# A change to a kernel

A Trainium2 kernel in raw Bass. Each change is traced through the code before it is run; then its result is given, and at the end why.

## The inputs

From the reference program:

~~~python
kernel_name = 'mk_lm_tower_d2_tok_ids1024_r4_63945b'
~~~

The reference program's inputs, by name, type and shape:

~~~text
x: int32 [16, 128]
L0_tok_domain_map: int32 [50257]
L0_tok_emb_table: float32 [50257, 256]
L0_tok_W_exp: float32 [8, 32, 256]
L0_tok_W_proj: float32 [8, 256, 32]
L0_attn_W_dq: float32 [128, 256]
L0_attn_W_uq: float32 [256, 128]
L0_attn_W_dkv: float32 [128, 256]
L0_attn_W_uk: float32 [256, 128]
L0_attn_W_uv: float32 [256, 128]
L0_attn_W_o: float32 [256, 256]
L0_ffn_gate_w: float32 [256, 8]
L0_ffn_gate_b: float32 [8]
L0_ffn_expert_w: float32 [8, 256, 256]
L0_ffn_expert_b: float32 [8, 256]
L1_attn_conv_w: float32 [256, 4]
L1_attn_in_w: float32 [64, 256]
L1_attn_in_b: float32 [64]
L1_attn_dt_w: float32 [16, 256]
L1_attn_dt_b: float32 [16]
L1_attn_tr_w: float32 [64, 16]
L1_attn_out_w: float32 [256, 64]
L1_attn_out_b: float32 [256]
L1_ffn_w_gate: float32 [704, 256]
L1_ffn_w_up: float32 [704, 256]
L1_ffn_w_down: float32 [256, 704]
~~~

## The kernel

This version passes the check below. Parts that the changes do not touch are left out, as marked.

~~~python
import concourse.bass as bass
from concourse import mybir
from contextlib import ExitStack
F32 = mybir.dt.float32
BF16 = mybir.dt.bfloat16
I32 = mybir.dt.int32
ALU = mybir.AluOpType
ACT = mybir.ActivationFunctionType
AX = mybir.AxisListType
SEQS = 16
T = 128
D = 256
KD = D // 128
# ... lines 14 to 19 left out
QUARTERS = 4
# ... lines 21 to 23 left out
STATE = 64
RANK = 16
TAPS = 4
INNER = 704
KI = 6
BLOCK = 16
# ... lines 30 to 32 left out
PAIRS = SEQS // 2
EXPONENT_BITS = 0x7F800000
HALF_BIT = 0x00400000
MAGIC = float(2 ** 22)
WEIGHT_ROUNDINGS = 2
TIE_DOWN = 1.0 + 2.0 ** -22
def tower(nc, ids, domain_map, emb_table, w_expand, w_project, w_dq, w_uqT, w_dq_rows, w_dkv,
          w_uq, w_uk, w_uv, w_oT, gate_w, gate_b, expert_w, expert_b, conv_w, in_wT, in_b, dt_wT,
          dt_b, tr_wT, out_wT, out_b, w_gate, w_up, w_down, out):
    ctx = ExitStack()
    with ctx:
        def sb(name, shape, dt=F32):
            return ctx.enter_context(nc.sbuf_tensor(name, shape, dt))
        def sem(name):
            return ctx.enter_context(nc.semaphore(name))
        def sems(name, count):
            return [sem(f"{name}{k}") for k in range(count)]
        hidden = sb("hidden", [T, SEQS, D])
# ... lines 51 to 55 left out
        ident = sb("ident", [128, 128])
# ... lines 57 to 79 left out
        outw_sb = sb("outw_sb", [STATE + 1, D])
# ... lines 81 to 84 left out
        wguT = sb("wguT", [128, KD, 2 * INNER])
        wdT = sb("wdT", [128, KI, D])
# ... lines 87 to 122 left out
        proj_all = sb("proj_all", [STATE, T, SEQS])
        delta_all = sb("delta_all", [STATE, T + 1, SEQS])
        drive = probs[0:STATE, 0].rearrange("p h q -> p (h q)").rearrange("p (t s) -> p t s", s=SEQS)
        gated_all = probs[0:STATE, 1].rearrange("p h q -> p (h q)").rearrange("p (t s) -> p t s", s=SEQS)
        u_half = sb("u_half", [STATE, SEQS])
        u_tanh = sb("u_tanh", [STATE, SEQS])
        stT = sb("stT", [STATE + 1, 2, T])
        xa, xmag, xq, xqT = n2_tok, y_tok, n3_tok, n2T
        xsc = sb("xsc", [T, 2, 3, D // BLOCK])
        sil, hm = (wgu_tmp[:].rearrange("p k n -> p (k n)")[:, c * 2 * INNER:(c + 1) * 2 * INNER]
                   .rearrange("p (u n) -> p u n", u=2) for c in (0, 1))
        hmag, hq = (wgu_mag[:].rearrange("p k n -> p (k n)")[:, c * 2 * INNER:(c + 1) * 2 * INNER]
                    .rearrange("p (u n) -> p u n", u=2) for c in (0, 1))
        hqT = probsT[:].rearrange("p u h q -> p (u h) q")[:, 0:2 * KI, :].rearrange("p (u k) q -> p u k q", u=2)
# ... lines 137 to 145 stand in the diff
        gathered = sem("gathered")
        stored = sems("stored", 2)
        pool_set = sem("pool_set")
        masks_set = sem("masks_set")
        dve_set = sem("dve_set")
        route_step = sem("route_step")
        prep_pe = sem("prep_pe")
        prep_copied = sem("prep_copied")
        wt_pe = sem("wt_pe")
        wt_copied = sem("wt_copied")
        base_copied = sem("base_copied")
        baseT_done, xT_ready = sem("baseT_done"), sem("xT_ready")
        expand_done, masked = sem("expand_done"), sem("masked")
        maskT_done, eT_ready = sem("maskT_done"), sem("eT_ready")
        proj_done, h1_done = sem("proj_done"), sem("h1_done")
        ln_stats, ln_aggr = sems("ln_stats", 4), sems("ln_aggr", 4)
        ln_eps, ln_rstd, ln_norm = sems("ln_eps", 4), sems("ln_rstd", 4), sems("ln_norm", 4)
        xnT_done, nT_ready = sem("xnT_done"), sem("nT_ready")
        lat_done, lat_ready = sem("lat_done"), sem("lat_ready")
        q_done, q_ready = sem("q_done"), sem("q_ready")
        k_done, k_ready = sem("k_done"), sem("k_ready")
        v_done, v_ready = sem("v_done"), sem("v_ready")
        s_done, s_max, p_ready = sems("s_done", 4), sems("s_max", 4), sems("p_ready", 4)
        pt_done, pt_ready = sems("pt_done", 4), sems("pt_ready", 4)
        y_done, y_rsum, y_scaled, h2_done = sem("y_done"), sem("y_rsum"), sem("y_scaled"), sem("h2_done")
        xn2T_done, n2T_ready = sem("xn2T_done"), sem("n2T_ready")
        gate_done, gate_max, gate_exp = sem("gate_done"), sem("gate_max"), sem("gate_exp")
        gate_step = sems("gate_step", 5)
        w_ready = sem("w_ready")
        wT_done, wT_ready, bias_done = sem("wT_done"), sem("wT_ready"), sem("bias_done")
        moe_done, moe_read = sems("moe_done", 4), sems("moe_read", 4)
        mix_step = sems("mix_step", 2)
        h3_done = sem("h3_done")
        xn3T_done, n3T_ready = sem("xn3T_done"), sem("n3T_ready")
        in_done, p_stored, dt_ready = sem("in_done"), sem("p_stored"), sem("dt_ready")
        delta_done, d_stored = sem("delta_done"), sem("d_stored")
        scan_step = sem("scan_step")
        tanh_done, gated_done, u_ready = sem("tanh_done"), sem("gated_done"), sem("u_ready")
# ... lines 184 to 190 stand in the diff
        block = ctx.enter_context(nc.Block())
        def wait(eng, s, value):
            if isinstance(value, int) and value <= 0:
                return
            eng.wait_ge(s, value)
        def wait_apart(eng, s, value):
            if not isinstance(value, int):
                eng.wait_ge(s, 1)
            eng.wait_ge(s, value)
        def counts(eng, i):
# ... lines 201 to 206 stand in the diff
            if isinstance(i, int):
                return tensor[:, 2 * i + u, :]
            return tensor[:, bass.ds(2 * i + u, 1), :].rearrange("p s d -> p (s d)")
        def over_pairs(eng, body):
            body(-1, front=True, back=False)
            body(0, front=True, back=True)
            with eng.Fori(1, PAIRS - 1) as i:
                body(i, front=True, back=True)
            body(PAIRS - 1, front=False, back=True)
        a_loads = [
# ... lines 217 to 248 left out
        def _(sp):
            sp.dma_start(ids_sb[:], ids).then_inc(ids_loaded, 16)
            for dst, src in b_loads:
                sp.dma_start(dst, src).then_inc(b_weights, 16)
            for dst, src in a_loads:
                sp.dma_start(dst, src).then_inc(a_weights, 16)
            with sp.Fori(0, PAIRS) as i:
                for u in (0, 1):
                    sp.wait_ge(res_ready, 2 * i + u + 1)
                    sp.dma_start(out[bass.ds(2 * i + u, 1), :, :].rearrange("b p n -> p (b n)"),
                                 res[:, u, :]).then_inc(stored[u], 16)
            for u in (0, 1):
                sp.wait_ge(stored[u], 16 * PAIRS)
        @block.gpsimd
        def _(pool):
# ... lines 264 to 271 left out
            pool.memset(ident[:], 1.0).then_inc(pool_set, 1)
# ... lines 273 to 279 left out
            pool.affine_select(out=ident[:], in_=ident[:], compare_op=ALU.is_equal, fill=0.0, base=0,
# ... lines 281 to 285 left out
            pool.wait_ge(gathered, 32 * SEQS)
            def rstd_of(k, u, n):
                pool.wait_ge(ln_aggr[k], n)
                pool.tensor_tensor(rstd[:, k, u, :], meanvar[:, k, u, 1:2], ln_eps_col[:],
                                   ALU.add).then_inc(ln_eps[k], 1)
                pool.wait_ge(ln_eps[k], n)
                pool.tensor_tensor(rstd[:, k, u, :], rstd[:, k, u, :], minus_half[:],
                                   ALU.pow).then_inc(ln_rstd[k], 1)
            def body(i, front, back):
                before, n = counts(pool, i) if back else (None, None)
                fbefore, fn = counts(pool, i + 1) if front else (None, None)
                for u in (0, 1):
                    if front:
                        wait(pool, baseT_done, fbefore)
                        pool.tensor_copy(x_tok[:, u, :], seq(hidden, i + 1, u)).then_inc(base_copied, 1)
                if back:
                    rstd_of(1, 0, n[0])
                if front:
                    rstd_of(0, 0, fn[0])
                    rstd_of(0, 1, fn[1])
                if back:
                    rstd_of(1, 1, n[1])
                    rstd_of(2, 0, n[0])
# ... lines 309 to 332 stand in the diff
            pe.wait_ge(a_weights, 16 * len(a_loads))
            for k in range(KD):
                last = mm(pfront[0][:, 0:LATENT], wuq_sb[:, k, :], wuk_sb[:, k, :],
                          start=(k == 0), stop=(k == KD - 1))
            last.then_inc(prep_pe, 1)
            for k in range(KD):
                last = mm(pback[0][:, 0:D], wuv_sb[:, k, :], woT_sb[:, k, :],
                          start=(k == 0), stop=(k == KD - 1))
            last.then_inc(prep_pe, 1)
            pe.wait_ge(prep_copied, 1)
            mm(pfront[1][:, 0:D], uk_prod[:], wdqr_sb[:], start=True, stop=True).then_inc(prep_pe, 1)
            pe.wait_ge(masks_set, 3)
            def transposes(bank, src, rows=T, chunks=KD):
                for k in range(chunks):
                    last = nc.tensor.transpose(bank[:, k * 128:k * 128 + rows], src[:, k * 128:(k + 1) * 128],
                                               ident[:])
                return last
            def body(i, front, back):
                before, n = counts(pe, i) if back else (None, None)
                fbefore, fn = counts(pe, i + 1) if front else (None, None)
                def scores(u):
                    for g in range(QUARTERS):
                        if u == 0:
                            wait(pe, moe_read[g], before)
# ... lines 357 to 368 left out
                def attend(u):
# ... lines 370 to 379 left out
                    def values_quarter(g):
                        pe.wait_ge(pt_ready[g], n[u])
                        if g == 0:
                            pe.wait_ge(v_ready, n[u])
                            wait(pe, d_stored, before)
# ... lines 385 to 396 left out
                def gate(u):
                    pe.wait_ge(ln_norm[1], n[u])
                    transposes(pback[u], n2_tok[:, u, :]).then_inc(xn2T_done, 1)
# ... lines 400 to 416 left out
                def expert_bias(u):
                    pe.wait_ge(w_ready, n[u])
                    nc.tensor.transpose(pback[u][0:EXPERTS, 0:T], g_w[:, u, :], ident[:]).then_inc(wT_done, 1)
                    pe.wait_ge(wT_ready, n[u])
                    mm(pback[u][:, 0:D], wT[:, u, :], expb_sb[:], start=True, stop=True).then_inc(bias_done, 1)
                def recurrence_inputs(u):
                    pe.wait_ge(ln_norm[2], n[u])
                    transposes(pback[u], n3_tok[:, u, :]).then_inc(xn3T_done, 1)
                    pe.wait_ge(n3T_ready, n[u])
                    now = [(TAPS - 1, k) for k in range(KD)]
                    steps = [now[0]] + [(j, k) for j in range(TAPS - 1) for k in range(KD)] + [now[1]]
# ... lines 428 to 437 left out
                if front:
                    for u in (0, 1):
                        pe.wait_ge(base_copied, fn[u])
                        wait(pe, v_ready, fbefore)
                        transposes(pfront[u], x_tok[:, u, :]).then_inc(baseT_done, 1)
                if back:
                    scores(0)
                if front:
                    for u in (0, 1):
                        pe.wait_ge(xT_ready, fn[u])
# ... lines 448 to 453 left out
                if front:
                    for u in (0, 1):
                        pe.wait_ge(masked, fn[u])
                        transposes(pfront[u], e_tok[:, u, :]).then_inc(maskT_done, 1)
                if back:
                    attend(0)
                if front:
                    for u in (0, 1):
                        pe.wait_ge(eT_ready, fn[u])
# ... lines 463 to 469 left out
                if front:
                    for u in (0, 1):
                        pe.wait_ge(ln_norm[0], fn[u])
                        transposes(pfront[u], n_tok[:, u, :]).then_inc(xnT_done, 1)
# ... lines 474 to 477 left out
                if front:
                    for u in (0, 1):
                        pe.wait_ge(nT_ready, fn[u])
# ... lines 481 to 489 left out
                if front:
                    for u in (0, 1):
                        pe.wait_ge(lat_ready, fn[u])
# ... lines 493 to 499 left out
                if front:
                    for u in (0, 1):
                        pe.wait_ge(q_ready, fn[u])
# ... lines 503 to 509 left out
                if front:
                    for u in (0, 1):
                        pe.wait_ge(k_ready, fn[u])
                        mm(pfront[u][:, 0:D], latT[:, u, 1, :], veff_sb[:], start=True,
# ... lines 514 to 518 left out
            over_pairs(pe, body)
            pe.wait_ge(qh[9], WEIGHT_ROUNDINGS)
            pe.wait_ge(moe_read[3], SEQS)
            n_tiles = 2 * INNER // 128
            job = 0
            for m in range(n_tiles):
                bank = job % QUARTERS
                if job >= QUARTERS:
                    pe.wait_ge(wt_copied, job - QUARTERS + 1)
                for k in range(KD):
                    last = nc.tensor.transpose(pq[:, bank, k * 128:(k + 1) * 128],
                                               wgu_raw[:, m, k * 128:(k + 1) * 128], ident[:])
                last.then_inc(wt_pe, 1)
                job += 1
            for k in range(KI):
                bank = job % QUARTERS
                pe.wait_ge(wt_copied, job - QUARTERS + 1)
                rows = min(128, INNER - 128 * k)
                for m in range(KD):
                    last = nc.tensor.transpose(pq[0:rows, bank, m * 128:(m + 1) * 128],
                                               wd_raw[:, m, k * 128:k * 128 + rows], ident[:])
# ... lines 540 to 592 stand in the diff
                nc.scalar.activation(dst, src, ACT.Copy, **kw).then_inc(s, 1)
            act.wait_ge(prep_pe, 1)
            copy(uk_prod[:], pfront[0][:, 0:LATENT], prep_copied)
            act.wait_ge(prep_pe, 2)
            copy(veff_sb[:], pback[0][:, 0:D], prep_copied)
            act.wait_ge(prep_pe, 3)
            act.wait_ge(dve_set, 2)
            copy(keff_pad[:, :, :, 0:HS],
                 pfront[1][:, 0:D].rearrange("p (g c d) -> p c g d", g=QUARTERS, d=HS), prep_copied)
            def body(i, front, back):
                before, n = counts(act, i) if back else (None, None)
                fbefore, fn = counts(act, i + 1) if front else (None, None)
                def exps(u):
                    for g in range(QUARTERS):
                        act.wait_ge(s_max[g], n[u])
                        if g == 0:
                            wait(act, pt_done[3], before)
                        for j in range(HPQ):
                            h = HPQ * g + j
                            last = nc.scalar.activation(probs[:, u, h, :], pq[:, g, j * T:(j + 1) * T], ACT.Exp,
                                                        bias=neg_max[:, u, h:h + 1])
                        last.then_inc(p_ready[g], 1)
                def probs_out(u, g):
                    act.wait_ge(pt_done[g], n[u])
                    copy(probsT[:, u, HPQ * g:HPQ * (g + 1), :].rearrange("p h q -> p (h q)"),
                         pq[:, g, :], pt_ready[g])
                def gate(u):
                    act.wait_ge(xn2T_done, n[u])
                    copy(n2T[:, u].rearrange("p k t -> p (k t)"), pback[u][:, 0:D], n2T_ready)
# ... lines 622 to 633 left out
                if front:
                    for u in (0, 1):
                        act.wait_ge(baseT_done, fn[u])
# ... lines 637 to 640 left out
                if front:
                    for u in (0, 1):
                        act.wait_ge(maskT_done, fn[u])
# ... lines 644 to 650 left out
                if front:
                    for u in (0, 1):
                        act.wait_ge(xnT_done, fn[u])
                        copy(nT[:, u].rearrange("p k t -> p (k t)"), pfront[u][:, 0:D], nT_ready)
# ... lines 655 to 657 left out
                if front:
                    for u in (0, 1):
                        act.wait_ge(lat_done, fn[u])
                        copy(latT[:, u].rearrange("p k t -> p (k t)"), pfront[u][:, 0:D], lat_ready)
                if back:
                    recurrence_inputs(0)
                    expert_bias(1)
                if front:
                    for u in (0, 1):
                        act.wait_ge(q_done, fn[u])
                        copy(qT[:, u].rearrange("p g t -> p (g t)"), pfront[u][:, :], q_ready, scale=HS ** -0.5)
                    for u in (0, 1):
                        act.wait_ge(k_done, fn[u])
                        copy(kT[:, u].rearrange("p g t -> p (g t)"), pfront[u][:, :], k_ready)
                if back:
                    recurrence_inputs(1)
            over_pairs(act, body)
# ... lines 675 to 735 stand in the diff
            V.memset(n3T[:], 0.0).then_inc(dve_set, 1)
            V.memset(stT[:], 1.0).then_inc(dve_set, 1)
            V.memset(ones_row[:], 1.0).then_inc(dve_set, 1)
            V.memset(delta_all[:, T, :], 0.0).then_inc(dve_set, 1)
            dve.wait_ge(b_weights, 16 * len(b_loads))
# ... lines 741 to 747 stand in the diff
            V.tensor_copy(wuq_pad[:, :, :, 0:HS],
                          wuqT_sb[:].rearrange("p (g c d) -> p c g d", g=QUARTERS, d=HS)).then_inc(dve_set, 1)
            for j in range(TAPS):
                for k in range(KD):
                    if j == TAPS - 1:
                        last = V.scalar_tensor_tensor(out=intap[:, j, k, 0:STATE], in0=inw_sb[:, k, :],
                                                      scalar=convw_sb[:, k, j:j + 1], in1=inw_sb[:, k, :],
                                                      op0=ALU.mult, op1=ALU.add)
                    else:
                        last = V.tensor_scalar(intap[:, j, k, 0:STATE], inw_sb[:, k, :],
                                               convw_sb[:, k, j:j + 1], None, ALU.mult)
            last.then_inc(dve_set, 1)
            dve.wait_ge(gathered, 32 * SEQS)
            dve.wait_ge(pool_set, 5 + DOMAINS)
            V.tensor_copy(dom_f[:], dom_i[:]).then_inc(route_step, 1)
            dve.wait_ge(route_step, 1)
# ... lines 764 to 774 stand in the diff
                                ALU.mult).then_inc(ln_norm[k], 1)
            def body(i, front, back):
                before, n = counts(dve, i) if back else (None, None)
                fbefore, fn = counts(dve, i + 1) if front else (None, None)
                def maxima(u):
                    for g in range(QUARTERS):
                        dve.wait_ge(s_done[g], n[u])
                        V.tensor_reduce(neg_max[:, u, HPQ * g:HPQ * (g + 1)],
                                        pq[:, g, :].rearrange("p (h k) -> p h k", h=HPQ), AX.X, ALU.max,
                                        negate=True).then_inc(s_max[g], 1)
                def probs_out(u, g):
                    dve.wait_ge(pt_done[g], n[u])
                    V.tensor_copy(probsT[:, u, HPQ * g:HPQ * (g + 1), :].rearrange("p h q -> p (h q)"),
                                  pq[:, g, :]).then_inc(pt_ready[g], 1)
                def attention_out(u):
                    yv = pback[u][:, 0:HEADS * (HS + 1)].rearrange("p (h d) -> p h d", h=HEADS)
                    dve.wait_ge(y_done, n[u])
                    V.reciprocal(rsum[:, u, :], yv[:, :, HS]).then_inc(y_rsum, 1)
                    dve.wait_ge(y_rsum, n[u])
                    V.tensor_tensor(y_tok[:, u, :].rearrange("p (h d) -> p h d", h=HEADS), yv[:, :, 0:HS],
                                    rsum[:, u, :].unsqueeze(2).to_broadcast([T, HEADS, HS]),
                                    ALU.mult).then_inc(y_scaled, 1)
                    dve.wait_ge(y_scaled, n[u])
                    V.tensor_tensor(seq(hidden, i, u), seq(hidden, i, u), y_tok[:, u, :], ALU.add).then_inc(h2_done, 1)
                    ln_stat(1, u, n[u], seq(hidden, i, u), h2_done)
                def gate(u):
                    dve.wait_ge(gate_done, n[u])
                    V.tensor_reduce(g_small[:, u, 0:1], pback[u][:, 0:EXPERTS], AX.X, ALU.max,
                                    negate=True).then_inc(gate_max, 1)
                def gate_weights(u):
                    dve.wait_ge(gate_exp, n[u])
                    V.reciprocal(g_small[:, u, 2:3], g_small[:, u, 1:2]).then_inc(gate_step[0], 1)
                    dve.wait_ge(gate_step[0], n[u])
                    V.tensor_scalar(g_prob[:, u, :], g_exp[:, u, :], g_small[:, u, 2:3], None,
                                    ALU.mult).then_inc(gate_step[1], 1)
# ... lines 810 to 814 left out
                    V.scalar_tensor_tensor(out=g_small[:, u, 4:5], in0=g_small[:, u, 3:4], scalar=0.0,
                                           in1=g_small[:, u, 3:4], op0=ALU.is_equal,
                                           op1=ALU.add).then_inc(gate_step[3], 1)
                    dve.wait_ge(gate_step[3], n[u])
                    V.reciprocal(g_small[:, u, 5:6], g_small[:, u, 4:5]).then_inc(gate_step[4], 1)
                    dve.wait_ge(gate_step[4], n[u])
                    V.tensor_scalar(g_w[:, u, :], g_kept[:, u, :], g_small[:, u, 5:6], None,
                                    ALU.mult).then_inc(w_ready, 1)
                def mix(u):
# ... lines 824 to 838 left out
                    dve.wait_ge(moe_read[QUARTERS - 1], n[u])
                    V.tensor_tensor(acc[:, u, :], acc[:, u, :], acc2[:, u, :], ALU.add).then_inc(mix_step[0], 1)
                    dve.wait_ge(bias_done, n[u])
                    dve.wait_ge(mix_step[0], n[u])
                    V.tensor_tensor(acc[:, u, :], pback[u][:, 0:D], acc[:, u, :], ALU.add).then_inc(mix_step[1], 1)
                    dve.wait_ge(mix_step[1], n[u])
                    V.tensor_tensor(seq(hidden, i, u), seq(hidden, i, u), acc[:, u, :], ALU.add).then_inc(h3_done, 1)
# ... lines 846 to 850 left out
                def projected(u):
                    dve.wait_ge(in_done, n[u])
                    V.tensor_scalar(step_major(proj_all, u), pback[u][0:STATE, 0:T], inb_sb[:], None,
                                    ALU.add).then_inc(p_stored, 1)
                def deltas(u):
                    dve.wait_ge(delta_done, n[u])
                    V.tensor_copy(step_major(delta_all, u), pback[u][0:STATE, 0:T]).then_inc(d_stored, 1)
                if back:
                    maxima(0)
                if front:
                    for u in (0, 1):
                        dve.wait_ge(expand_done, fn[u])
                        V.tensor_tensor(e_tok[:, u, :].rearrange("p (n e) -> p n e", n=DOMAINS),
                                        pfront[u][:, 0:D].rearrange("p (n e) -> p n e", n=DOMAINS),
                                        seq(routed, i + 1, u).unsqueeze(2).to_broadcast([T, DOMAINS, EXPAND]),
                                        ALU.mult).then_inc(masked, 1)
# ... lines 867 to 871 left out
                if front:
                    for u in (0, 1):
                        dve.wait_ge(proj_done, fn[u])
                        V.scalar_tensor_tensor(out=seq(hidden, i + 1, u), in0=pfront[u][:, 0:D], scalar=0.1,
                                               in1=seq(hidden, i + 1, u), op0=ALU.mult, op1=ALU.add).then_inc(h1_done, 1)
# ... lines 877 to 897 left out
                if front:
                    for u in (0, 1):
                        dve.wait_ge(v_done, fn[u])
                        V.tensor_copy(v_aug[:, u, :, 0:HS],
                                      pfront[u][:, 0:D].rearrange("p (h d) -> p h d", h=HEADS)).then_inc(v_ready, 1)
# ... lines 903 to 905 left out
            over_pairs(dve, body)
            dve.wait_ge(d_stored, SEQS)
            dve.wait_ge(p_stored, SEQS)
            V.tensor_scalar(u_half[:], delta_all[:, 0, :], 0.5, None, ALU.mult).then_inc(u_ready, 1)
            V.tensor_tensor(drive[:], proj_all[:], delta_all[:, 1:T + 1, :], ALU.add).then_inc(scan_step, 1)
            dve.wait_ge(scan_step, 1)
            V.tensor_scalar(drive[:], drive[:], 0.5, None, ALU.mult).then_inc(scan_step, 1)
            dve.wait_ge(scan_step, 2)
            dve.wait_ge(u_ready, 1)
            for t in range(T):
                dve.wait_ge(tanh_done, t + 1)
                V.scalar_tensor_tensor(out=gated_all[:, t, :], in0=u_tanh[:], scalar=1.0, in1=u_half[:],
                                       op0=ALU.add, op1=ALU.mult).then_inc(gated_done, 1)
                dve.wait_ge(gated_done, t + 1)
                V.scalar_tensor_tensor(out=u_half[:], in0=gated_all[:, t, :], scalar=0.5, in1=drive[:, t, :],
                                       op0=ALU.mult, op1=ALU.add).then_inc(u_ready, 1)
            n_tiles = 2 * INNER // 128
            for job in range(n_tiles + KI):
                bank = job % QUARTERS
                dve.wait_ge(wt_pe, job + 1)
                if job < n_tiles:
                    V.tensor_copy(wguT[:, :, job * 128:(job + 1) * 128],
                                  pq[:, bank, 0:D].rearrange("p (k n) -> p k n", k=KD)).then_inc(wt_copied, 1)
                else:
# ... lines 930 to 977 stand in the diff
    from concourse.bass_utils import run_bass_kernel_spmd
    x = {k: np.asarray(v) for k, v in inputs.items()}
    p = "L0_attn_"
    laid = {
        "ids": x["x"].T,
        "domain_map": x["L0_tok_domain_map"].reshape(-1, 1),
        "emb_table": x["L0_tok_emb_table"],
        "w_expand": x["L0_tok_W_exp"].reshape(DOMAINS * EXPAND, D).T,
        "w_project": x["L0_tok_W_proj"].transpose(0, 2, 1).reshape(DOMAINS * EXPAND, D),
        "w_dq": x[p + "W_dq"].T,
# ... lines 988 to 1016 left out
    args.append(nc.dram_tensor("result", (SEQS, T, D), F32, kind="ExternalOutput").ap())
# ... lines 1018 to 1020 left out
~~~

## The check

Each version is built for the chip and then run in the instruction-level simulator with its race detector on. The run must end, and the outputs must be finite and agree with the reference within bounds. A version can fail by a data race, a semaphore race, a deadlock, NaN or inf, wrong values, a read of memory that it has not written, or a refusal by the build. The simulator fills memory that was never written with NaN and refuses most reads of bytes that still belong to an earlier tile.

## Change 1, to the kernel above

~~~diff
--- before.py
+++ after.py
@@ -137,9 +137,13 @@
         hsc = sb("hsc", [T, 2, 3, INNER // BLOCK])
         res = sb("res", [T, 2, D])
         wsc = sb("wsc", [128, 3, 2 * INNER // 128 * D // BLOCK])
-        pq = ctx.enter_context(nc.psum_tensor("pq", [128, QUARTERS, 512], F32))
-        pback = [ctx.enter_context(nc.psum_tensor(f"pback{u}", [128, 512], F32)) for u in (0, 1)]
-        pfront = [ctx.enter_context(nc.psum_tensor(f"pfront{u}", [128, 512], F32)) for u in (0, 1)]
+        psum = ctx.enter_context(nc.psum_tensor("psum", [128, 8, 512], F32))
+        pq = psum[:, 0:4, :]
+        pback = [psum[:, 4 + u, :] for u in (0, 1)]
+        pfront = [psum[:, 6 + u, :] for u in (0, 1)]
+        pgu = [psum[:, 3 * u:3 * u + 3, :].rearrange("p b n -> p (b n)") for u in (0, 1)]
+        poutp, pxT = psum[:, 6, 0:D], psum[:, 6, D:2 * D]
+        pdown = [psum[:, 7, u * D:(u + 1) * D] for u in (0, 1)]
         ids_loaded = sem("ids_loaded")
         a_weights = sem("a_weights")
         b_weights = sem("b_weights")
@@ -184,7 +188,7 @@
         st_ready, outp_done, h4_done = sem("st_ready"), sem("outp_done"), sem("h4_done")
         qx = sems("qx", 10)
         xqT_done, xqT_ready = sem("xqT_done"), sem("xqT_ready")
-        gu_done, sil_tanh, sil_gate, hm_ready = sem("gu_done"), sem("sil_tanh"), sem("sil_gate"), sem("hm_ready")
+        gu_done, sil_gate, hm_ready = sem("gu_done"), sem("sil_gate"), sem("hm_ready")
         qh = sems("qh", 10)
         hqT_done, hqT_ready = sems("hqT_done", 2), sems("hqT_ready", 2)
         down_done, res_ready = sem("down_done"), sem("res_ready")
@@ -201,6 +205,18 @@
             if isinstance(i, int):
                 return 2 * i, [2 * i + 1, 2 * i + 2]
             return eng.snap(2 * i), [eng.snap(2 * i + 1), eng.snap(2 * i + 2)]
+        def count(eng, i, u, ahead=0):
+            return 2 * i + u + ahead + 1 if isinstance(i, int) else eng.snap(2 * i + (u + ahead + 1))
+        def over_steps(eng, step):
+            step(0, 0, 3)
+            step(0, 1, 3)
+            with eng.Fori(1, PAIRS - 2) as i:
+                step(i, 0, 3)
+                step(i, 1, 3)
+            step(PAIRS - 2, 0, 3)
+            step(PAIRS - 2, 1, 2)
+            step(PAIRS - 1, 0, 1)
+            step(PAIRS - 1, 1, 0)
         def later(eng, n, by):
             return n + by if isinstance(n, int) else eng.snap(n + by)
         def seq(tensor, i, u):
@@ -309,24 +325,40 @@
                     rstd_of(2, 1, n[1])
             over_pairs(pool, body)
             def states(i, u, n):
-                if isinstance(n, int) and n <= 2:
-                    pool.wait_ge(gated_done, T)
                 wait(pool, outp_done, later(pool, n, -2))
                 g, p = ((x[:, :, 2 * i + u] if isinstance(i, int)
                          else x[:, :, bass.ds(2 * i + u, 1)].rearrange("p t s -> p (t s)"))
                         for x in (gated_all, proj_all))
                 pool.tensor_tensor(stT[0:STATE, u, :], g, p, ALU.add).then_inc(st_ready, 1)
-            def c_body(i, front, back):
-                if back:
-                    _, n = counts(pool, i)
-                    if front or not isinstance(i, int) or True:
-                        states(i, 1, n[1])
-                        rstd_of(3, 1, n[1])
-                if front:
-                    _, fn = counts(pool, i + 1)
-                    states(i + 1, 0, fn[0])
-                    rstd_of(3, 0, fn[0])
-            over_pairs(pool, c_body)
+            def rescale(values, scales, dst, given, n):
+                v3, d3 = (x.rearrange("p (b e) -> p b e", e=BLOCK) for x in (values, dst))
+                pool.tensor_tensor(d3, v3, scales.unsqueeze(2).to_broadcast(list(v3.shape)),
+                                   ALU.mult).then_inc(given, 1)
+            def x_rescaled(u, n):
+                pool.wait_ge(qx[8], n)
+                wait(pool, xqT_done, later(pool, n, -2))
+                rescale(xa[:, u, :], xsc[:, u, 1, :], xq[:, u, :], qx[9], n)
+            def h_rescaled(u, n):
+                pool.wait_ge(qh[8], later(pool, n, WEIGHT_ROUNDINGS))
+                wait(pool, hqT_done[1], later(pool, n, -2))
+                rescale(hm[:, u, :], hsc[:, u, 1, :], hq[:, u, :], qh[9], n)
+            pool.wait_ge(gated_done, T)
+            states(0, 0, 1)
+            states(0, 1, 2)
+            rstd_of(3, 0, 1)
+            x_rescaled(0, 1)
+            rstd_of(3, 1, 2)
+            states(1, 0, 3)
+            x_rescaled(1, 2)
+            def step(i, u, left):
+                if left >= 3:
+                    states(i + 1 + u, 1 - u, count(pool, i, u, 3))
+                if left >= 2:
+                    rstd_of(3, u, count(pool, i, u, 2))
+                h_rescaled(u, count(pool, i, u))
+                if left >= 2:
+                    x_rescaled(u, count(pool, i, u, 2))
+            over_steps(pool, step)
         @block.tensor
         def _(pe):
             mm = nc.tensor.matmul
@@ -540,53 +572,54 @@
                 last.then_inc(wt_pe, 1)
                 job += 1
             pe.wait_ge(wt_copied, job)
-            def c_front(u, n):
+            def outp(u, n):
                 pe.wait_ge(st_ready, n)
-                mm(pfront[u][:, 0:D], stT[:, u, :], outw_sb[:], start=True, stop=True).then_inc(outp_done, 1)
+                wait(pe, h4_done, later(pe, n, -1))
+                mm(poutp, stT[:, u, :], outw_sb[:], start=True, stop=True).then_inc(outp_done, 1)
+            def x_transposed(u, n):
                 pe.wait_ge(qx[9], n)
-                transposes(pfront[u], xq[:, u, :]).then_inc(xqT_done, 1)
-            def c_up(u, n):
+                wait(pe, xqT_ready, later(pe, n, -1))
+                transposes(pxT, xq[:, u, :]).then_inc(xqT_done, 1)
+            def gate_up(u, n):
                 pe.wait_ge(xqT_ready, n)
-                wait(pe, hm_ready, later(pe, n, -1))
                 for c in range(3):
                     c0, c1 = c * 512, min((c + 1) * 512, 2 * INNER)
                     for k in range(KD):
-                        last = mm(pq[:, c, 0:c1 - c0], xqT[:, u, k, :], wguT[:, k, c0:c1],
+                        last = mm(pgu[u][:, c0:c1], xqT[:, u, k, :], wguT[:, k, c0:c1],
                                   start=(k == 0), stop=(k == KD - 1))
                 last.then_inc(gu_done, 1)
-            def c_down(u, n):
+            def down(u, n):
                 pe.wait_ge(qh[9], later(pe, n, WEIGHT_ROUNDINGS))
-                wait(pe, hqT_ready[0], later(pe, n, -1))
-                for k in range(4):
-                    last = nc.tensor.transpose(pq[:, 3, k * 128:(k + 1) * 128], hq[:, u, k * 128:(k + 1) * 128],
-                                               ident[:])
-                last.then_inc(hqT_done[0], 1)
-                for k in range(4, KI):
-                    rows = min(128, INNER - 128 * k)
-                    last = nc.tensor.transpose(pback[u][0:rows, (k - 4) * 128:(k - 3) * 128],
-                                               hq[:, u, k * 128:k * 128 + rows], ident[:])
-                last.then_inc(hqT_done[1], 1)
-                pe.wait_ge(hqT_ready[0], n)
-                pe.wait_ge(hqT_ready[1], n)
                 for k in range(KI):
                     rows = min(128, INNER - 128 * k)
-                    last = mm(pback[u][:, 256:256 + D], hqT[0:rows, u, k, :], wdT[0:rows, k, :],
+                    last = nc.tensor.transpose(pgu[u][0:rows, k * 128:(k + 1) * 128],
+                                               hq[:, u, k * 128:k * 128 + rows], ident[:])
+                    if k == 3:
+                        last.then_inc(hqT_done[0], 1)
+                last.then_inc(hqT_done[1], 1)
+                wait(pe, res_ready, later(pe, n, -2))
+                for k in range(KI):
+                    rows = min(128, INNER - 128 * k)
+                    if k in (0, 4):
+                        pe.wait_ge(hqT_ready[k // 4], n)
+                    last = mm(pdown[u], hqT[0:rows, u, k, :], wdT[0:rows, k, :],
                               start=(k == 0), stop=(k == KI - 1))
                 last.then_inc(down_done, 1)
-            def c_body(i, front, back):
-                if back:
-                    _, n = counts(pe, i)
-                    c_front(1, n[1])
-                    c_down(0, n[0])
-                    c_up(1, n[1])
-                if front:
-                    _, fn = counts(pe, i + 1)
-                    c_front(0, fn[0])
-                if back:
-                    c_down(1, n[1])
-                if front:
-                    c_up(0, fn[0])
-            over_pairs(pe, c_body)
+            outp(0, 1)
+            outp(1, 2)
+            x_transposed(0, 1)
+            gate_up(0, 1)
+            x_transposed(1, 2)
+            outp(0, 3)
+            def step(i, u, left):
+                if left >= 1:
+                    gate_up(1 - u, count(pe, i, u, 1))
+                down(u, count(pe, i, u))
+                if left >= 2:
+                    x_transposed(u, count(pe, i, u, 2))
+                if left >= 3:
+                    outp(1 - u, count(pe, i, u, 3))
+            over_steps(pe, step)
         @block.scalar
         def _(act):
             def copy(dst, src, s, **kw):
@@ -675,61 +708,61 @@
             for t in range(T):
                 act.wait_ge(u_ready, t + 1)
                 nc.scalar.activation(u_tanh[:], u_half[:], ACT.Tanh).then_inc(tanh_done, 1)
-            def c_front(u, n):
+            def x_transposed(u, n):
                 act.wait_ge(xqT_done, n)
-                copy(xqT[:, u].rearrange("p k t -> p (k t)"), pfront[u][:, 0:D], xqT_ready)
-            def c_silu(u, n):
+                copy(xqT[:, u].rearrange("p k t -> p (k t)"), pxT, xqT_ready)
+            def silu(u, n):
                 act.wait_ge(gu_done, n)
-                nc.scalar.activation(sil[:, u, :], pq[:, 0:2, :].rearrange("p b n -> p (b n)")[:, 0:INNER],
-                                     ACT.Tanh, scale=0.5).then_inc(sil_tanh, 1)
-            def c_down(u, n):
+                wait(act, hm_ready, later(act, n, -2))
+                nc.scalar.activation(sil[:, u, :], pgu[u][:, 0:INNER], ACT.Silu).then_inc(sil_gate, 1)
+            def h_transposed(u, n):
                 act.wait_ge(hqT_done[0], n)
-                copy(hqT[:, u, 0:4, :].rearrange("p k t -> p (k t)"), pq[:, 3, :], hqT_ready[0])
+                copy(hqT[:, u, 0:4, :].rearrange("p k t -> p (k t)"), pgu[u][:, 0:512], hqT_ready[0])
                 act.wait_ge(hqT_done[1], n)
                 rows = INNER - 128 * (KI - 1)
-                nc.scalar.activation(hqT[:, u, KI - 2, :], pback[u][:, 0:T], ACT.Copy)
-                copy(hqT[0:rows, u, KI - 1, :], pback[u][0:rows, T:2 * T], hqT_ready[1])
-            def c_body(i, front, back):
-                if back:
-                    _, n = counts(act, i)
-                    c_front(1, n[1])
-                    c_down(0, n[0])
-                    c_silu(1, n[1])
-                if front:
-                    _, fn = counts(act, i + 1)
-                    c_front(0, fn[0])
-                if back:
-                    c_down(1, n[1])
-                if front:
-                    c_silu(0, fn[0])
-            over_pairs(act, c_body)
+                nc.scalar.activation(hqT[:, u, KI - 2, :], pgu[u][:, 512:640], ACT.Copy)
+                copy(hqT[0:rows, u, KI - 1, :], pgu[u][0:rows, 640:768], hqT_ready[1])
+            x_transposed(0, 1)
+            silu(0, 1)
+            x_transposed(1, 2)
+            def step(i, u, left):
+                if left >= 1:
+                    silu(1 - u, count(act, i, u, 1))
+                h_transposed(u, count(act, i, u))
+                if left >= 2:
+                    x_transposed(u, count(act, i, u, 2))
+            over_steps(act, step)
         @block.vector
         def _(dve):
             V = nc.vector
-            def fp4(src, tmp, mag, dst, sc, steps, n):
+            def fp4(k, src, tmp, mag, dst, sc, steps, n):
                 s3, t3, d3 = (x.rearrange("p (b e) -> p b e", e=BLOCK) for x in (src, tmp, dst))
-                def per_block(k):
-                    return sc[:, k, :].unsqueeze(2).to_broadcast([s3.shape[0], s3.shape[1], BLOCK])
-                V.tensor_reduce(sc[:, 0, :], s3, AX.X, ALU.max, apply_absolute_value=True).then_inc(steps[0], 1)
-                dve.wait_ge(steps[0], n)
-                V.tensor_scalar(sc[:, 1, :], sc[:, 0, :], 1.0 / 6.0, 1e-12, ALU.mult, ALU.max).then_inc(steps[1], 1)
-                dve.wait_ge(steps[1], n)
-                V.tensor_scalar(sc[:, 0, :], sc[:, 1, :], TIE_DOWN, None, ALU.mult).then_inc(steps[2], 1)
-                dve.wait_ge(steps[2], n)
-                V.reciprocal(sc[:, 2, :], sc[:, 0, :]).then_inc(steps[3], 1)
-                dve.wait_ge(steps[3], n)
-                V.tensor_tensor(t3, s3, per_block(2), ALU.mult).then_inc(steps[4], 1)
-                dve.wait_ge(steps[4], n)
-                V.tensor_scalar(mag.bitcast(I32), tmp.bitcast(I32), EXPONENT_BITS, HALF_BIT,
-                                ALU.bitwise_and, ALU.bitwise_or).then_inc(steps[5], 1)
-                dve.wait_ge(steps[5], n)
-                V.tensor_scalar(mag, mag, 1.5, MAGIC, ALU.max, ALU.mult).then_inc(steps[6], 1)
-                dve.wait_ge(steps[6], n)
-                V.tensor_tensor(tmp, tmp, mag, ALU.add).then_inc(steps[7], 1)
-                dve.wait_ge(steps[7], n)
-                V.tensor_tensor(tmp, tmp, mag, ALU.subtract).then_inc(steps[8], 1)
-                dve.wait_ge(steps[8], n)
-                V.tensor_tensor(d3, t3, per_block(1), ALU.mult).then_inc(steps[9], 1)
+                def per_block(c):
+                    return sc[:, c, :].unsqueeze(2).to_broadcast([s3.shape[0], s3.shape[1], BLOCK])
+                if k > 0:
+                    dve.wait_ge(steps[k - 1], n)
+                if k == 0:
+                    V.tensor_reduce(sc[:, 0, :], s3, AX.X, ALU.max, apply_absolute_value=True).then_inc(steps[0], 1)
+                elif k == 1:
+                    V.tensor_scalar(sc[:, 1, :], sc[:, 0, :], 1.0 / 6.0, 1e-12, ALU.mult,
+                                    ALU.max).then_inc(steps[1], 1)
+                elif k == 2:
+                    V.tensor_scalar(sc[:, 0, :], sc[:, 1, :], TIE_DOWN, None, ALU.mult).then_inc(steps[2], 1)
+                elif k == 3:
+                    V.reciprocal(sc[:, 2, :], sc[:, 0, :]).then_inc(steps[3], 1)
+                elif k == 4:
+                    V.tensor_tensor(t3, s3, per_block(2), ALU.mult).then_inc(steps[4], 1)
+                elif k == 5:
+                    V.tensor_scalar(mag.bitcast(I32), tmp.bitcast(I32), EXPONENT_BITS, HALF_BIT,
+                                    ALU.bitwise_and, ALU.bitwise_or).then_inc(steps[5], 1)
+                elif k == 6:
+                    V.tensor_scalar(mag, mag, 1.5, MAGIC, ALU.max, ALU.mult).then_inc(steps[6], 1)
+                elif k == 7:
+                    V.tensor_tensor(tmp, tmp, mag, ALU.add).then_inc(steps[7], 1)
+                elif k == 8:
+                    V.tensor_tensor(tmp, tmp, mag, ALU.subtract).then_inc(steps[8], 1)
+                else:
+                    V.tensor_tensor(d3, t3, per_block(1), ALU.mult).then_inc(steps[9], 1)
             V.memset(wuq_pad[:], 0.0).then_inc(dve_set, 1)
             V.memset(keff_pad[:], 0.0).then_inc(dve_set, 1)
             V.memset(v_aug[:], 1.0).then_inc(dve_set, 1)
@@ -741,7 +774,8 @@
             for done, raw in ((1, wgu_raw), (2, wd_raw)):
                 width = raw.shape[1] * raw.shape[2]
                 flat, tmp, mag = (x[:].rearrange("p k n -> p (k n)")[:, 0:width] for x in (raw, wgu_tmp, wgu_mag))
-                fp4(flat, tmp, mag, flat, wsc[:, :, 0:width // BLOCK], qh, done)
+                for k in range(10):
+                    fp4(k, flat, tmp, mag, flat, wsc[:, :, 0:width // BLOCK], qh, done)
                 dve.wait_ge(qh[9], done)
             dve.wait_ge(a_weights, 16 * len(a_loads))
             dve.wait_ge(dve_set, 7)
@@ -764,11 +798,15 @@
             V.tensor_tensor(routed[:], dom_f[:].unsqueeze(2).to_broadcast([T, SEQS, DOMAINS]),
                             dom_no[:].unsqueeze(1).to_broadcast([T, SEQS, DOMAINS]), ALU.is_equal).then_inc(route_step, 1)
             dve.wait_ge(route_step, 2)
-            def ln_stat(k, u, n, x, ready):
+            def ln_stats_of(k, u, n, x, ready):
                 wait_apart(dve, ready, n)
                 V.bn_stats(stats[:, k, u, :], x).then_inc(ln_stats[k], 1)
+            def ln_aggregate(k, u, n):
                 wait_apart(dve, ln_stats[k], n)
                 V.bn_aggr(meanvar[:, k, u, :], stats[:, k, u, :]).then_inc(ln_aggr[k], 1)
+            def ln_stat(k, u, n, x, ready):
+                ln_stats_of(k, u, n, x, ready)
+                ln_aggregate(k, u, n)
             def ln_apply(k, u, n, x, dst):
                 dve.wait_ge(ln_rstd[k], n)
                 V.tensor_scalar(dst, x, meanvar[:, k, u, 0:1], rstd[:, k, u, :], ALU.subtract,
@@ -930,48 +968,71 @@
                     k = job - n_tiles
                     rows = min(128, INNER - 128 * k)
                     V.tensor_copy(wdT[0:rows, k, :], pq[0:rows, bank, 0:D]).then_inc(wt_copied, 1)
-            def c_front(i, u, n):
+            def add_outp(i, u, n):
                 dve.wait_ge(outp_done, n)
-                V.tensor_tensor(seq(hidden, i, u), pfront[u][:, 0:D], seq(hidden, i, u), ALU.add).then_inc(h4_done, 1)
-                ln_stat(3, u, n, seq(hidden, i, u), h4_done)
+                V.tensor_tensor(seq(hidden, i, u), poutp, seq(hidden, i, u), ALU.add).then_inc(h4_done, 1)
+            def x_norm(i, u, n):
+                wait(dve, qx[9], later(dve, n, -2))
                 ln_apply(3, u, n, seq(hidden, i, u), xa[:, u, :])
-                dve.wait_ge(ln_norm[3], n)
-                fp4(xa[:, u, :], xa[:, u, :], xmag[:, u, :], xq[:, u, :], xsc[:, u], qx, n)
-            def c_silu(u, n):
-                g = pq[:, 0:2, :].rearrange("p b n -> p (b n)")[:, 0:INNER]
-                y = pq[:, 1:3, :].rearrange("p b n -> p (b n)")[:, INNER - 512:2 * INNER - 512]
-                dve.wait_ge(sil_tanh, n)
-                V.scalar_tensor_tensor(out=sil[:, u, :], in0=sil[:, u, :], scalar=1.0, in1=g,
-                                       op0=ALU.add, op1=ALU.mult).then_inc(sil_gate, 1)
+            def x_fp4(k, u, n):
+                if k == 0:
+                    dve.wait_ge(ln_norm[3], n)
+                fp4(k, xa[:, u, :], xa[:, u, :], xmag[:, u, :], xq[:, u, :], xsc[:, u], qx, n)
+            def h_product(u, n):
                 dve.wait_ge(sil_gate, n)
-                V.scalar_tensor_tensor(out=hm[:, u, :], in0=sil[:, u, :], scalar=0.5, in1=y,
-                                       op0=ALU.mult, op1=ALU.mult).then_inc(hm_ready, 1)
-            def c_quant(u, n):
-                dve.wait_ge(hm_ready, n)
-                fp4(hm[:, u, :], hm[:, u, :], hmag[:, u, :], hq[:, u, :], hsc[:, u], qh,
+                wait(dve, qh[9], later(dve, n, WEIGHT_ROUNDINGS - 2))
+                V.tensor_tensor(hm[:, u, :], sil[:, u, :], pgu[u][:, INNER:2 * INNER],
+                                ALU.mult).then_inc(hm_ready, 1)
+            def h_fp4(k, u, n):
+                if k == 0:
+                    dve.wait_ge(hm_ready, n)
+                fp4(k, hm[:, u, :], hm[:, u, :], hmag[:, u, :], hq[:, u, :], hsc[:, u], qh,
                     later(dve, n, WEIGHT_ROUNDINGS))
-            def c_out(i, u, n, earlier):
+            def result(i, u, n, stores_before):
                 dve.wait_ge(down_done, n)
-                wait(dve, stored[u], earlier)
-                V.tensor_tensor(res[:, u, :], pback[u][:, 256:256 + D], seq(hidden, i, u), ALU.add).then_inc(res_ready, 1)
-            def c_body(i, front, back):
-                if back:
-                    before, n = counts(dve, i)
-                    c_front(i, 1, n[1])
-                    c_silu(1, n[1])
-                    earlier = 16 * i if isinstance(i, int) else dve.snap(16 * i)
-                    c_out(i, 0, n[0], earlier)
-                if front:
-                    _, fn = counts(dve, i + 1)
-                    c_front(i + 1, 0, fn[0])
-                if back:
-                    c_quant(1, n[1])
-                if front:
-                    c_silu(0, fn[0])
-                    c_quant(0, fn[0])
-                if back:
-                    c_out(i, 1, n[1], earlier)
-            over_pairs(dve, c_body)
+                wait(dve, stored[u], stores_before)
+                V.tensor_tensor(res[:, u, :], pdown[u], seq(hidden, i, u), ALU.add).then_inc(res_ready, 1)
+            for u in (0, 1):
+                add_outp(0, u, u + 1)
+                ln_stat(3, u, u + 1, seq(hidden, 0, u), h4_done)
+                x_norm(0, u, u + 1)
+                for k in range(9):
+                    x_fp4(k, u, u + 1)
+            h_product(0, 1)
+            def step(i, u, left):
+                n, after = count(dve, i, u), count(dve, i, u, 2)
+                if left >= 2:
+                    add_outp(i + 1, u, after)
+                h_fp4(0, u, n)
+                if left >= 2:
+                    ln_stats_of(3, u, after, seq(hidden, i + 1, u), h4_done)
+                h_fp4(1, u, n)
+                if left >= 2:
+                    ln_aggregate(3, u, after)
+                h_fp4(2, u, n)
+                h_fp4(3, u, n)
+                if left >= 2:
+                    x_norm(i + 1, u, after)
+                h_fp4(4, u, n)
+                for k in range(4):
+                    if left >= 2:
+                        x_fp4(k, u, after)
+                    h_fp4(5 + k, u, n)
+                if left >= 2:
+                    x_fp4(4, u, after)
+                if isinstance(i, int):
+                    if 2 * i + u > 0:
+                        result(i - 1 + u, 1 - u, n - 1, 16 * (i - 1 + u))
+                else:
+                    result(i - 1 + u, 1 - u, count(dve, i, u, -1),
+                           dve.snap(16 * i - 16) if u == 0 else dve.snap(16 * i))
+                for k in range(5, 9):
+                    if left >= 2:
+                        x_fp4(k, u, after)
+                if left >= 1:
+                    h_product(1 - u, count(dve, i, u, 1))
+            over_steps(dve, step)
+            result(PAIRS - 1, 1, SEQS, 16 * (PAIRS - 1))
 def kernel(**inputs):
     import numpy as np
     import concourse.bacc as bacc
~~~

### Trace

1. The diff in order.
- PSUM: one `psum` [128, 8, 512]. `pq` takes banks 0-3, `pback` 4-5, `pfront` 6-7. New names are `pgu[0]` banks 0-2, `pgu[1]` banks 3-5, `poutp` bank 6 columns 0:256, `pxT` bank 6 columns 256:512, and `pdown[u]`, the halves of bank 7.
- Semaphores: `sil_tanh` goes.
- Helpers: `count`, `over_steps`.
- Pool: `states`, `x_rescaled`, `h_rescaled` (now the only incrementers of `qx[9]` and, after the weights, `qh[9]`).
- PE: `outp`, `x_transposed`, `gate_up`, `down`.
- ACT: `x_transposed`, one Silu, `h_transposed`.
- DVE: `fp4` one stage at a time, `ln_stat` split in two, and `add_outp`, `x_norm`, `h_product`, `result` interleaved.

2. Size and operands. Eight banks of 2 KiB make exactly 16 KiB per partition, as before. Every matmul or transpose destination stays inside one bank: `gate_up` uses c0 = 0, 512, 1024, and `down` puts k = 0..3 in the first bank of `pgu[u]` and k = 4, 5 in the second. The Pool operands `xa`, `xsc`, `xq`, `hm`, `hsc`, `hq`, `stT` are all SBUF. The ScalarE page lists Silu, and dropping the tanh form needs no factor 0.5: silu(g)·y equals 0.5·(1+tanh(g/2))·g·y. The formula holds.

3. Trip counts. `over_steps` runs i = 0, then 1..5 in the loop, then 6 and 7: 16 steps. At i=0,u=0 `states(1, 1, 4)` writes sequence 3, n = 4. At i=1,u=1 it is `states(3, 0, 7)`, sequence 6. At i=6,u=0 it is `states(7, 1, 16)`, the last. `result` at step (0,1) takes n = 1; in the loop at u=0 it takes pair i-1, half 1, store bound 16(i-1); the tail call takes n = 16 with bound 112. All 16 results appear with the right counts.

4. Can the start deadlock? PE: outp 1, outp 2 (needs `h4_done` 1), x transpose 1 (`qx[9]` 1), gate_up 1 (`xqT_ready` 1), x transpose 2, outp 3. Pool: states 1, 2, rstd 1, x rescale 1, rstd 2, states 3 (`outp_done` 1), x rescale 2. DVE supplies `ln_aggr[3]` 1 and 2 and `qx[8]` 1 and 2 before `h_product(0, 1)`, which needs only Silu 1. In step (0,0) DVE needs `outp_done` 3, already issued; Pool needs `ln_aggr[3]` 3, then `qh[8]` 3, then `qx[8]` 3, in the order in which DVE produces them. PE then does gate_up 2, down 1, x transpose 3, outp 4. Later, `down(1, 2)` waits for no result, and `down(0, 3)` waits for `res_ready` 1, given in step (0,1). The last steps only omit work. No cycle.

5. SBUF slot reuse. `xa[u]` is rewritten by `x_norm` after `qx[9]` n-2; `xq[u]` after `xqT_done` n-2; `hm[u]` after `qh[9]` of n-2; `hq[u]` after `hqT_done[1]` n-2; `sil[u]` after `hm_ready` n-2; `stT[:, u]` after `outp_done` n-2. `xqT[u]` is rewritten after `xqT_done` n, and gate_up n-2 is ahead of that transpose on PE, whose matmuls complete in program order per the Trainium skill's TensorE page. `hqT[u]` is protected the same way. `fp4` waits on the preceding stage's semaphore at each k above 0, and k=0 waits on `ln_norm[3]` or `hm_ready`. Each closes.

6. `pgu` banks. `gate_up` n+1 on slot 1-u follows down n-1 on PE, which waited for both `hqT_ready` counts, so the ACT reads are over. DVE's product read is over by `hm_ready`, upstream of `qh[9]`. `down` transposes over `pgu[u]` only after `qh[9]`, behind Silu and the product. ACT reads chunks 0-3 while PE writes chunks 4-5, in different banks. Sound.

7. Bank 6 now holds both `poutp` and `pxT`. Is an ACT read of `pxT` ordered against the next PE write to `poutp`? PE issues `x_transposed(1, 2)`, then `outp(0, 3)`, whose waits are
`pe.wait_ge(st_ready, n)`
`wait(pe, h4_done, later(pe, n, -1))`.
Here st_ready must be 3 and h4_done 2. Pool issues states 3 before x rescale 2, and `h4_done` 2 lies upstream of the x chain that gave `qx[9]` 2. Both are met before the transpose starts. So outp 3 follows transpose 2 with nothing to hold it. ACT meanwhile does `act.wait_ge(xqT_done, n)` with n = 2 and copies `pxT`, on all 128 partitions of bank 6. No wait on `xqT_ready` 2 stands before outp 3; the next is before x transpose 3. The columns differ, but bank and quadrants are the same.

8. The PSUM page of the Trainium skill says that two engines on one bank × 32-partition quadrant collide even on disjoint columns, and asks for guarding by bank. Every step repeats the pattern: `x_transposed(u, n+2)` then `outp(1 - u, n+3)`, while ACT copies. ACT's copy is released by the end of the transpose, and `outp` follows the transpose on PE with nothing to hold it.

9. The reverse pair at the prologue: DVE's `add_outp(0, 1, 2)` reads `poutp` after stage 8 of x 1, while Pool's rescale 1 lets PE write `pxT`. PE's transpose 1 waits on `qx[9]` 1 and not on `h4_done` 2, so that pair is unordered too.

10. Bank 7. DVE issues `result` for n-1 after stage 8 of h n. PE's `down` n needs `qh[9]` for n, which Pool gives from stage 8, and `res_ready` n-2. For n=2 the read of `pdown[0]` and the matmuls into `pdown[1]` have no edge between them. Same bank again. The `start=True` clearing of bits leaves finished data alone, so the values are not the issue.

11. Weighing. Counts, reuse by address and progress all hold. The surviving fault is bank sharing: ACT's `pxT` copy against PE's `poutp` matmul is first met at outp 3, and is close to certain to overlap; the bank 7 pair comes later. The run should be stopped by the race detector as a PSUM bank conflict. The doubt left is whether the detector judges by bank or only by address.

Verdict before the run: it fails with a data race (chance of passing: 27 in 100).

### Result

The version failed with a data race.

~~~text
PsumBankConflict: PSUM bank conflict (core 0): PE WRITE(psum) and the earlier DVE READ(psum) both use PSUM bank 6, partitions 0-31, and nothing orders them: the earlier instruction is DVE instruction #984 and engine PE is only synchronized with DVE instructions through #983.
Prior Instruction I-3566 : DVE TensorTensor wait:S[outp_done]>=2 out=[dt.float32@hidden_set+256:[[4096, 128], [1, 256]]] in=[dt.float32@psum_set+3072:[[4096, 128], [1, 256]], dt.float32@hidden_set+256:[[4096, 128], [1, 256]]] op=AluOpType.add  update:S[h4_done]++1
Current Instruction I-1427 :  PE Matmult wait:S[qx9]>=1 out=[dt.float32@psum_set+3328:[[4096, 128], [1, 128]]] in=[dt.float32@ident_set:[[128, 128], [1, 128]], dt.float32@n3_tok_set:[[512, 128], [1, 128]]] start_tensor_calc=True stop_tensor_calc=True is_transpose=True tile_size=(128, 128) tile_position=(0, 0) 
~~~

## Trying a fix

Step 9 found this pair. DVE #984 is `add_outp(0, 1, 2)` reading `poutp`; the PE Matmult waiting on `qx9` >= 1 is `x_transposed(0, 1)`, whose wait reaches only #983. Steps 7, 8 and 10 name the same slip at `outp(0, 3)` and `pdown`; all are mended.

~~~diff
--- before.py
+++ after.py
@@ -579,6 +579,6 @@
             def x_transposed(u, n):
                 pe.wait_ge(qx[9], n)
-                wait(pe, xqT_ready, later(pe, n, -1))
                 transposes(pxT, xq[:, u, :]).then_inc(xqT_done, 1)
+                pe.wait_ge(xqT_ready, n)
             def gate_up(u, n):
                 pe.wait_ge(xqT_ready, n)
@@ -598,5 +598,5 @@
                         last.then_inc(hqT_done[0], 1)
                 last.then_inc(hqT_done[1], 1)
-                wait(pe, res_ready, later(pe, n, -2))
+                wait(pe, res_ready, later(pe, n, -1))
                 for k in range(KI):
                     rows = min(128, INNER - 128 * k)
@@ -608,4 +608,5 @@
             outp(0, 1)
             outp(1, 2)
+            pe.wait_ge(h4_done, 2)
             x_transposed(0, 1)
             gate_up(0, 1)
~~~

PE now writes bank 6 only after the previous reader has finished: `h4_done` 2 before transpose 1, and `xqT_ready` n before outp n+1. Later transposes have `h4_done` n upstream of `qx[9]`. `res_ready` n-1 orders bank 7. DVE can give result n-1 once down n-1 is finished, and ACT can copy without outp n+1, so no wait closes a cycle. A hidden fault elsewhere, such as Silu's values or a slot race, is the remaining risk. Chance of passing: 85 in 100.

The patched version passed the check.

The run confirms that the patched version passes the check; it was not run on a chip. The patch cures the fault by adding the missing order. It gives up the overlap of `outp` n+1 with ACT's copy of `pxT` n, and of the matmuls of `down` n with `result` n-1. By the code, issuing `x_transposed(0, 1)`, with its new wait for `xqT_ready` 1, before `outp(1, 2)` would also mend the prologue. The bank 7 wait was never tested alone.

## Why change 1 failed

In the kernel before the change, `pfront[u]` held both products of one u in a bank that the other u did not use, and `qx[9]` of the same u lay behind `h4_done`.

The deciding rule is the one on the Trainium skill's PSUM page: two engines on one bank × quadrant must be ordered, whatever the columns. That page measured errors and wrong reads when such accesses overlap, so results on a chip can be wrong.

The trace in hindsight. Step 9 names the reported pair exactly.

Step 11's "first met at outp 3" holds for the ACT/PE pair that it names, but the step leaves out the pair of step 9, which PE meets earlier, before `outp(0, 3)`. Step 7 passes over a nearer wait when it names x transpose 3: `gate_up(1, 2)`, issued right after `outp(0, 3)`, already waits for `xqT_ready` 2, though that is still too late for outp 3. Step 8 is false in "Every step repeats the pattern": `outp` is issued only where `left >= 3`, 13 of the 16 steps.

The result settles step 11's doubt: the detector judges by bank. The ACT/PE pair of step 7 and the bank 7 pair of step 10 are real by the code, though the run of the change stopped before either. The patched version leaves neither unordered: PE waits for `xqT_ready` n right after transpose n, and `down` waits for `res_ready` n-1.

To carry over. When a change packs buffers that had banks of their own into halves of one PSUM bank, list every engine's accesses to that bank, from the prologue on, and find a wait that orders each cross-engine pair that shares a 32-partition quadrant. Waits that guard each half alone need not order the pairs across the halves.
